# A change to a kernel

A Trainium2 kernel in raw Bass. Each change is traced through the code before it is run; then its result is given, and at the end why.

## The inputs

The reference program's inputs, by name, type and shape:

~~~text
x: float32 [4, 1024, 256]
ctx_1024: float32 [4, 154, 256]
g_xattn: float32 [1]
g_ffn: float32 [1]
L0_xattn_w_sim: float32 [768]
L0_xattn_b_sim: float32 [1]
L0_xattn_W_qv: float32 [1024, 256]
L0_xattn_b_qv: float32 [256]
L0_ffn_w_gate: float32 [768, 256]
L0_ffn_w_up: float32 [768, 256]
L0_ffn_w_down: float32 [256, 768]
~~~

## The kernel

This version passes the check below. Parts that the changes do not touch are left out, as marked.

~~~python
from contextlib import ExitStack
import concourse.bass as bass
from concourse import mybir
from concourse.alu_op_type import AluOpType as ALU
F32 = mybir.dt.float32
F32R = mybir.dt.float32r
F16 = mybir.dt.float16
BF16 = mybir.dt.bfloat16
I16 = mybir.dt.int16
U16 = mybir.dt.uint16
I32 = mybir.dt.int32
ACT = mybir.ActivationFunctionType
AX = mybir.AxisListType
RMAX = bass.bass_isa.ReduceOp.max
ds = bass.ds
P = 128
B, S, D = 4, 1024, 256
J = 154
JP = J // 2
FF = 768
KD = D // P
KF = FF // P
TOK = B * S
TB = S // P
NP = TB // 2
PT = 2 * P
HALF = TOK // 2
NU = 2 * KF
CH = 512
NC = TOK // CH
CD = 256
ND = TOK // CD
SLOTS = 4
QB = 32
NB = FF * D // P // QB
WE = FF * D // P
QMAX = 32767.0
EPS = 1e-12
LN_EPS = 1e-5
COLS = 320
W_SCALE = 2.0 ** 11
def build(nc, x, ctx, g_xattn, g_ffn, w_sim, b_sim, w_qv, b_qv, w_gate, w_up, w_down, out):
    x1_dram = nc.dram_tensor("x1_scratch", (TOK, D), F32, kind="Internal").ap()
    base = -(-nc.sbuf_base // 64) * 64
    top = [base]
    def region(size):
        at = top[0]
        top[0] += -(-size // 32) * 32
        assert top[0] <= nc.sbuf_usable_end, (top[0], nc.sbuf_usable_end)
        return [at, at + size]
    def place(where, name, shape, dt, size_of={F32: 4, F32R: 4, I32: 4, F16: 2, BF16: 2, I16: 2, U16: 2}):
        n = size_of[dt]
        for k in shape[1:]:
            n *= k
        at = where[0]
        where[0] += -(-n // 32) * 32
        assert where[0] <= where[1], (name, where)
        return nc.alloc_sbuf_tensor_at(name, shape, dt, offset=at)
# ... lines 59 to 66 left out
    def copy_of(r):
        return [r[0], r[1]]
# ... lines 69 to 71 left out
    def col(n=1):
        used[0] += n
        assert used[0] <= COLS
        return cols[:, used[0] - n:used[0]]
# ... lines 76 to 84 left out
    wuh = place(a, "wuh", [P, KD, FF], F16)
    wul = place(a, "wul", [P, KD, FF], F16)
# ... lines 87 to 124 left out
    w2b = place(a, "w2b", [P, KD, P], F32)
    wcol = place(a, "wcol", [P, 3 * KD], F32)
# ... lines 127 to 134 left out
    ones = place(a, "ones", [P, P], F32)
# ... lines 136 to 158 left out
    ps = [nc.alloc_psum_tensor(f"ps{i}", [P, 4, 512], F32) for i in range(2)]
# ... lines 160 to 168 left out
    with ExitStack() as stack:
        def sem(name):
            return stack.enter_context(nc.semaphore(name))
# ... lines 172 to 179 left out
        sd0_rdy, iota_rdy, pid_ps, pid_rdy, ident_rdy, mhalf_rdy, ones_rdy, rows_ps, tanh_rdy, bs_rdy, w2b_rdy = map(
            sem, ("sd0_rdy", "iota_rdy", "pid_ps", "pid_rdy", "ident_rdy", "mhalf_rdy", "ones_rdy", "rows_ps", "tanh_rdy", "bs_rdy", "w2b_rdy"))
        wcol_ps, wcol_rdy, txb_rdy = map(sem, ("wcol_ps", "wcol_rdy", "txb_rdy"))
# ... lines 183 to 201 left out
        xqi0_rdy, xqi_rdy, xh0_rdy, xh_rdy, xq_rdy, unit_ps, gm_done = map(
            sem, ("xqi0_rdy", "xqi_rdy", "xh0_rdy", "xh_rdy", "xq_rdy", "unit_ps", "gm_done"))
        half_free = [sem("half0_free"), sem("half1_free")]
        gbank_ps, ubank0_ps, ubank_ps, aubank_rdy = map(sem, ("gbank_ps", "ubank0_ps", "ubank_ps", "aubank_rdy"))
        gqv_rdy, gqa_rdy, gqp_rdy, sqv_rdy, sqp_rdy = map(sem, ("gqv_rdy", "gqa_rdy", "gqp_rdy", "sqv_rdy", "sqp_rdy"))
        ag_rdy, sig_rdy, p_rdy, pq_rdy, au_rdy, o_rdy = map(
            sem, ("ag_rdy", "sig_rdy", "p_rdy", "pq_rdy", "au_rdy", "o_rdy"))
# ... lines 209 to 214 left out
        def unit(t, k, hf):
            return t[:, ds(k, 1), hf * HALF:(hf + 1) * HALF].rearrange("p a n -> p (a n)")
        def half_of(t, u):
            return t[:, u // 2, (u % 2) * HALF:(u % 2 + 1) * HALF]
        def bank_of(q):
            return slice(q * CH, (q + 1) * CH)
        def ps_half(hf):
            return ps[hf][:].rearrange("p a n -> p (a n)")
        LAG = 7
        N = B * NP
        W_AT = [10, 14, 17]
        SCALES_AT = [9, 13, 15]
        VALUES_AT = [12, 16, 18]
        NORMS_AT = [12, 18, 20]
        NF = 2 * NP
        WARM = 24
        HC = P + D
        TURNS = [(0, 0), (0, 1), (0, 2), (1, 0), (1, 1), (1, 2), (2, 0), (2, 1), (2, 2)]
        TURN_AT = {19: (0, 1, 2), 20: (3, 4, 5), 21: (6, 7, 8)}
        L = N - 1
        w_banks = [hT_bank, s_bank, a_bank]
        def w_part(m, q, low):
            if m == 2:
                return (wdh, wdl)[low][:, 2 * q:2 * q + 2, :].rearrange("p k n -> p (k n)")
            return ((wgh, wgl), (wuh, wul))[m][low][:, :, q * D:(q + 1) * D]
        def w_seen(m, q):
            return w_banks[q] if m == 2 else w_banks[q].rearrange("p (k n) -> p k n", k=KD)
        def place_of(n):
            return n // NP, n % NP, (n // NP) % 2
        def last_f(t):
            return f_bank[1][:, 0:D] if t == 0 else hq_bank[:, 0:D]
        def down_ps(par):
            return ps[0][:, par * (CD // P):(par + 1) * (CD // P), 0:D]
        def ge(eng, s, n):
            if not isinstance(n, int) or n > 0:
                eng.wait_ge(s, n)
        def wait_h(eng, n):
            if n < NF:
                eng.wait_ge(hv_rdy, n + 1)
            else:
                eng.wait_ge(ha_norm_rdy, n - NF + 1)
        def plain(eng):
            eng.sem_inc(passed, 1)
        @block.sync
        def _(sp):
# ... lines 260 to 277 left out
            sp.wait_ge(x1_out, 16 * B)
            sp.wait_ge(unit_ps, 3 * NU)
            sp.wait_ge(o_rdy, NU + 1)
            for i in range(SLOTS):
                sp.dma_start(xo[:, i], x1_v[:, 2 * i:2 * i + 2, :]).then_inc(xo_in[i], 16)
            def store(g, i):
                sp.wait_ge(fin_rdy, g * SLOTS + i + 1)
                sp.dma_start(out_v[:, ds((g * SLOTS + i) * 2, 2), :], xo[:, i]).then_inc(out_out[i], 16)
# ... lines 286 to 303 left out
            def row_std(n):
                pool.wait_ge(vp_done, n + 1)
                q = slice((2 * n) % (2 * TB), (2 * n) % (2 * TB) + 2)
                pool.tensor_tensor(rstd[:, q], vp[:, q], mhalf[:, 0:2], ALU.pow).then_inc(rstd_rdy, 1)
            def y_std(n):
                pool.wait_ge(vp2_done, n + 1)
                ge(pool, y_rdy, n)
                pool.tensor_tensor(rstd2, vp2, mhalf[:, 0:2], ALU.pow).then_inc(pow2_done, 1)
                pool.wait_ge(pow2_done, n + 1)
                pool.tensor_tensor(nmr2, nm2, rstd2, ALU.mult).then_inc(rstd2_rdy, 1)
            def y_std_last():
                pool.wait_ge(y_rdy, L)
                for t in range(2):
                    pool.wait_ge(l_vp_done, t + 1)
                    pool.tensor_tensor(rstd2[:, t:t + 1], vp2[:, t:t + 1], mhalf[:, 0:1], ALU.pow).then_inc(l_rstd_rdy, 1)
            def weight_q(m, i):
                if i == 0:
                    pool.wait_ge(wri_rdy, m + 1)
                n = slice(i * NB // 2, (i + 1) * NB // 2)
                wm = wr[:, m, :].rearrange("p (n k) -> p n k", k=QB)[:, n, :]
                pool.tensor_tensor(wm, wm, wri[:, m % 2, n].unsqueeze(2).broadcast_to([P, NB // 2, QB]), ALU.mult).then_inc(wq_rdy, 1)
            def weight_n(m):
                pool.wait_ge(wqf_rdy, m + 1)
                wm = wr[:, m, :].rearrange("p (n k) -> p n k", k=QB)
                pool.tensor_tensor(wm, wm, wsc[:, m % 2].unsqueeze(2).broadcast_to([P, NB, QB]), ALU.mult).then_inc(wn_rdy, 1)
            def row_weigh(b):
                par = b % 2
                pool.wait_ge(eb_rdy, b + 1)
                for t in range(TB // 2, TB):
                    i_ = pool.tensor_scalar(h[:, par, t, :], h[:, par, t, :], eb[:, t:t + 1], 1.0, ALU.mult, ALU.mult)
                i_.then_inc(hp_rdy, 1)
            def row_pair(b):
                par = b % 2
                pool.wait_ge(hp_rdy, b + 1)
                pool.tensor_tensor(h[:, par, 4:6, :], h[:, par, 4:6, :], h[:, par, 6:8, :], ALU.add).then_inc(hsum_rdy, 1)
            def row_add(b):
                par = b % 2
                pool.wait_ge(ha_rdy, b + 1)
                pool.tensor_tensor(h[:, par, 0:2, :], h[:, par, 0:2, :], h[:, par, 2:4, :], ALU.add).then_inc(hsum_rdy, 1)
                pool.wait_ge(hsum_rdy, 3 * b + 2)
                pool.tensor_tensor(h[:, par, 0:2, :], h[:, par, 0:2, :], h[:, par, 4:6, :], ALU.add).then_inc(hsum_rdy, 1)
                pool.wait_ge(hsum_rdy, 3 * b + 3)
                pool.tensor_tensor(h[:, par, 0, :], h[:, par, 0, :], h[:, par, 1, :], ALU.add).then_inc(hs_rdy, 1)
            def bias_x(n):
                wait_h(pool, n)
                if n == 0:
                    pool.wait_ge(txb_rdy, 1)
                x_ = xa[:, 2 * n:2 * n + 2, :]
                pool.tensor_tensor(x_, x_, txb[:].unsqueeze(1).broadcast_to([P, 2, D]), ALU.add).then_inc(xb_rdy, 1)
# ... lines 353 to 383 left out
            def over_all(n):
                pool.wait_ge(loc_rdy, n)
                pool.partition_all_reduce(c_all[:, n:n + 1], c_loc[:, n:n + 1], P, RMAX).then_inc(all_rdy, 1)
            def gate_int(u):
                pool.tensor_scalar(half_of(gq, u), half_of(hid, u), c_cg, 1.0, ALU.mult, ALU.mult).then_inc(gqp_rdy, 1)
            def sigmoid_int(u):
                pool.wait_ge(sig_rdy, u + 1)
                pool.wait_ge(p_rdy, u)
                pool.tensor_scalar(sq[0][:], half_of(hid, u), 65536.0, 1.0, ALU.mult, ALU.mult).then_inc(sqp_rdy, 1)
# ... lines 393 to 403 left out
        def _(pe):
            def turn_context(b):
                pe.wait_ge(cx_in[b], 16)
                ge(pe, ngm_rdy, b - 1)
                ge(pe, hc_rdy, b - 2)
                ge(pe, cbi_rdy, b)
                for k in range(2):
                    for d in range(KD):
                        tr = pe.transpose(m_bank[:, d * J + k * JP:d * J + (k + 1) * JP],
                                          cx[b][0:JP, k, d * P:(d + 1) * P], ident[0:JP, 0:JP])
                tr.then_inc(cxT_ps, 1)
            def context_bias(b):
                pe.wait_ge(cxT_rdy, b + 1)
                ge(pe, hc_rdy, b - 1)
                for d in range(KD):
                    mm = pe.matmul(m_bank[:, 0:J], w2b[:, d, :], cxT[:, d, :], start=(d == 0), stop=(d == KD - 1))
                mm.then_inc(cbi_ps, 1)
            def turn_h(n):
                b, s, par = place_of(n)
                wait_h(pe, n)
                ge(pe, hT_rdy, n)
                for d in range(KD):
                    for t in range(2):
                        tr = pe.transpose(hT_bank[:, d * PT + t * P:d * PT + (t + 1) * P],
                                          h[:, par, 2 * s + t, d * P:(d + 1) * P], ident[:])
                tr.then_inc(hT_ps, 1)
# ... lines 430 to 442 left out
            def turn_a(n):
                pe.wait_ge(a_rdy, n + 1)
                ge(pe, aT_rdy, n)
                for k in range(2):
                    for t in range(2):
                        tr = pe.transpose(a_bank[0:JP, k * PT + t * P:k * PT + (t + 1) * P],
                                          sc[:, n % 3, t, k * JP:(k + 1) * JP], ident[:])
                tr.then_inc(at_ps, 1)
            def attend(n):
                b, s, par = place_of(n)
                pe.wait_ge(aT_rdy, n + 1)
                ge(pe, hqT_rdy, n)
                for d in range(KD):
                    for k in range(2):
                        mm = pe.matmul(hq_bank[:, d * PT:(d + 1) * PT], cx[b][0:JP, k, d * P:(d + 1) * P],
                                       aT[0:JP, n % 3, k, :], start=k == 0, stop=k == 1)
                mm.then_inc(hq_ps, 1)
# ... lines 460 to 493 left out
            def project_rest(b):
                n, par = b * NP, b % 2
                pe.wait_ge(we_rdy, b + 1)
                for t in range(2):
                    q = slice(t * P, (t + 1) * P)
                    o_ = f_bank[n % 2][:, t * D:(t + 1) * D]
                    for d in range(KD):
                        mm = pe.matmul(o_, hT[:, par, d, q], we[:, par, d, :], start=False, stop=t == 1 and d == KD - 1)
                mm.then_inc(f_ps, 1)
            def turn_y(n):
                pe.wait_ge(y_rdy, n + 1)
                ge(pe, yT_rdy, n)
                for d in range(KD):
                    for t in range(2):
                        tr = pe.transpose(y_bank[:, d * PT + t * P:d * PT + (t + 1) * P],
                                          yb[:, n % 2, t, d * P:(d + 1) * P], ident[:])
                tr.then_inc(yT_ps, 1)
            def turn_y_last(t):
                pe.wait_ge(l_y_rdy, t + 1)
                ge(pe, yT_rdy, L)
                for d in range(KD):
                    tr = pe.transpose((y_bank if t == 0 else hq_bank)[:, d * P:(d + 1) * P],
                                      yb[:, L % 2, t, d * P:(d + 1) * P], ident[:])
                tr.then_inc(l_yT_ps, 1)
            def keep_warm(n):
                for i in range(n):
                    pe.matmul(f_bank[0], wgh[:, 0, 0:P], wgl[:, 0, 0:CH], start=True, stop=True)
            def batch_max(b):
                pe.wait_ge(diag_rdy, b + 1)
                pe.wait_ge(cbi_rdy, min(b + 2, B))
                pe.matmul(m_bank[:, 0:P], ones[:], diag[:], start=True, stop=True).then_inc(m_ps, 1)
            def batch_cols(b):
                pe.wait_ge(hs_rdy, b + 1)
                pe.wait_ge(cxT_rdy, min(b + 3, B))
                for d in range(KD):
                    pe.matmul(m_bank[:, HC + d:HC + d + 1], h[:, b % 2, 0, d * P:(d + 1) * P], ones[:, 0:1], start=True, stop=True)
                pe.matmul(m_bank[:, HC + KD:HC + KD + 1], ones[:], c_es, start=True, stop=True).then_inc(hc_ps, 1)
            def weight_max(m):
                pe.wait_ge(wdiag_rdy, m + 1)
                pe.wait_ge(nm_rdy, min(W_AT[m], N))
                pe.matmul(s_bank[:, 3 * P:4 * P], ones[:], wdiag[:], start=True, stop=True).then_inc(wm_ps, 1)
            def turn_w(i):
                m, q = TURNS[i]
                pe.wait_ge(wn_rdy, m + 1)
                if i == 0:
                    pe.wait_ge(hT_rdy, N)
                    pe.wait_ge(hq_ps, N)
                elif i == 1:
                    pe.wait_ge(nm_rdy, N)
                    pe.wait_ge(wall_rdy, 3)
                elif i == 2:
                    pe.wait_ge(aT_rdy, N)
                else:
                    pe.wait_ge(wt_rdy, i - 2)
                for j in range(2):
                    for k in range(2):
                        at = (2 * q + j) * D + k * P if m < 2 else k * FF + (2 * q + j) * P
                        to = k * D + j * P if m < 2 else j * D + k * P
                        tr = pe.transpose(w_banks[q][:, to:to + P], wr[:, m, at:at + P], ident[:])
                tr.then_inc(wt_ps, 1)
            pe.wait_ge(iota_rdy, 1)
            pe.matmul(hq_bank[:, 0:1], diag[0:1, :], ones[0:1, 0:1], start=True, stop=True).then_inc(pid_ps, 1)
            pe.wait_ge(ident_rdy, 1)
            pe.wait_ge(wsim_in, 16)
            pe.transpose(f_bank[0][:, 0:3 * KD], wrow[:], ident[0:3 * KD, 0:3 * KD]).then_inc(wcol_ps, 1)
            pe.wait_ge(small_in, 16 * 4)
            pe.matmul(f_bank[1][:, 0:D], ones[0:1, :], row[0:1, 0:D], start=True, stop=True)
            pe.matmul(f_bank[1][:, D:D + 3], ones[0:1, :], row[0:1, D:D + 3], start=True, stop=True).then_inc(rows_ps, 1)
            turn_context(0)
            turn_h(0)
            pe.wait_ge(w2b_rdy, KD)
            context_bias(0)
            score(0)
            turn_h(1)
            score(1)
            turn_h(2)
            turn_a(0)
            turn_h(3)
            score(2)
            for m in range(3, N + LAG):
                b, s = m // NP, m % NP
                late = s == 3 and b < B
                if m == N:
                    score(m - 1)
                if LAG <= m and not late:
                    project(m - LAG, b - 1 if s == 1 and b < B else None)
                if LAG <= m and late:
                    project_first(b - 1)
                if 3 < m < N:
                    turn_h(m)
                if s == 3 and b + 1 < B:
                    turn_context(b + 1)
                if 3 < m < N:
                    score(m - 1)
# ... lines 588 to 614 left out
            pe.wait_ge(hc_rdy, B)
            pe.matmul(m_bank[:, 0:P], ones[:], diag[:], start=True, stop=True).then_inc(ym_ps, 1)
            keep_warm(10)
            def hidden_unit(k, hf, wh, wl, done, first, bank_ps=None):
                pe.wait_ge(half_free[hf], k + 1 + done)
                for q in range(4):
                    c = 4 * hf + q
                    n = slice(c * CH, (c + 1) * CH)
                    for d in range(KD):
                        if first:
                            pe.wait_ge(xh0_rdy if c == 0 and d == 0 else xh_rdy, 1 if c == 0 else c + 1)
                        for w_ in (wh, wl):
                            pe.matmul(ps[hf][:, q, :], w_[:, d, ds(k * P, P)], xh[:, d, n],
                                      start=d == 0 and w_ is wh, stop=False)
                    if first:
                        pe.wait_ge(xq_rdy, c + 1)
                    for d in range(KD):
                        mm = pe.matmul(ps[hf][:, q, :], wh[:, d, ds(k * P, P)], xl[:, d, n],
                                       start=False, stop=d == KD - 1)
                    if bank_ps is not None and q < 3:
                        mm.then_inc(bank_ps, 1)
                mm.then_inc(unit_ps, 1)
            def hidden(wh, wl, done, first, bank_ps, bank0_ps=None):
                with pe.Fori(0, KF - 1) as k:
                    for hf in range(2):
                        hidden_unit(k, hf, wh, wl, done, first)
                hidden_unit(KF - 1, 0, wh, wl, done, first, bank0_ps)
                hidden_unit(KF - 1, 1, wh, wl, done, first, bank_ps)
            pe.wait_ge(wt_rdy, 9)
            hidden(wgh, wgl, 0, True, gbank_ps)
            hidden(wuh, wul, KF, False, None)
            hidden(wuh, wul, 2 * KF, False, ubank_ps, ubank0_ps)
            def down(c, par):
                pe.wait_ge(oh_rdy, c + 1)
                ge(pe, fin_rdy, c - 1)
                for low in (False, True):
                    if low:
                        pe.wait_ge(os_rdy, c + 1)
                    for t in range(CD // P):
                        q = slice(t * P, (t + 1) * P)
                        for k in range(KF):
                            for o_, w_ in ((ol, wdh),) if low else ((oh, wdh), (oh, wdl)):
                                mm = pe.matmul(down_ps(par)[:, t], o_[:, par, k, q], w_[:, k, :],
                                               start=not low and k == 0 and w_ is wdh, stop=low and k == KF - 1)
                mm.then_inc(dn_ps, 1)
            def down_first():
                for g in range(3):
                    pe.wait_ge(oh0_rdy if g < 2 else oh_rdy, g + 1 if g < 2 else 1)
                    for t in range(CD // P):
                        for k in range(2 * g, 2 * g + 2):
                            for w_ in (wdh, wdl):
                                pe.matmul(down_ps(0)[:, t], oh[:, 0, k, t * P:(t + 1) * P], w_[:, k, :],
                                          start=k == 0 and w_ is wdh, stop=False)
                pe.wait_ge(os_rdy, 1)
                for t in range(CD // P):
                    for k in range(KF):
                        mm = pe.matmul(down_ps(0)[:, t], ol[:, 0, k, t * P:(t + 1) * P], wdh[:, k, :],
                                       start=False, stop=k == KF - 1)
                mm.then_inc(dn_ps, 1)
            def down_last():
                par = (ND - 1) % 2
                pe.wait_ge(oh_rdy, ND)
                pe.wait_ge(fin_rdy, ND - 2)
                for t in range(CD // P):
                    q = slice(t * P, (t + 1) * P)
                    for k in range(KF):
                        for w_ in (wdh, wdl):
                            pe.matmul(down_ps(par)[:, t], oh[:, par, k, q], w_[:, k, :], start=k == 0 and w_ is wdh, stop=False)
                    pe.wait_ge(os_rdy, ND)
                    for k in range(KF):
                        mm = pe.matmul(down_ps(par)[:, t], ol[:, par, k, q], wdh[:, k, :], start=False, stop=k == KF - 1)
                    mm.then_inc(dnl_ps if t == 0 else dn_ps, 1)
            pe.wait_ge(half_free[0], 3 * KF + 1)
            for i in range(WARM):
                pe.matmul(ps[0][:, i % 4, :], wdh[:, 0, 0:P], wdl[:, 0:2, :].rearrange("p k n -> p (k n)"), start=True, stop=True)
            down_first()
            for i in range(1, SLOTS):
                down(i, i % 2)
            with pe.Fori(1, ND // SLOTS - 1) as g:
                for i in range(SLOTS):
                    down(g * SLOTS + i, i % 2)
            for i in range(SLOTS - 1):
                down(ND - SLOTS + i, i % 2)
            down_last()
        @block.scalar
        def _(act):
            act.dma_start(wrow[:], wsim_v).then_inc(wsim_in, 16)
            act.dma_start(row[0:1, 0:D], b_qv.rearrange("(a n) -> a n", a=1)).then_inc(small_in, 16)
            for n, s in enumerate((g_xattn, g_ffn, b_sim)):
                act.dma_start(row[0:1, D + n:D + n + 1], s.rearrange("(a n) -> a n", a=1)).then_inc(small_in, 16)
            act.preload_act_table(ACT.Sqrt)
            act.wait_ge(vp_done, 1)
            act.activation(sd0, vp[:, 0:2], ACT.Sqrt).then_inc(sd0_rdy, 1)
            def norm_x(n):
                b, s, par = place_of(n)
                act.wait_ge(nmr_rdy, n - NF + 1)
                ge(act, hc_ps, b - 1)
                for t in range(2 * s, 2 * s + 2):
                    c = par * TB + t
                    a_ = act.activation(h[:, par, t, :], xa[:, b * TB + t, :], ACT.Identity,
                                        bias=nmr[:, c:c + 1], scale=rstd[:, c:c + 1])
                a_.then_inc(ha_norm_rdy, 1)
            def turned_h(n):
                b, s, par = place_of(n)
                act.wait_ge(hT_ps, n + 1)
                ge(act, f_ps, n - 2 * NP + 1)
                act.activation(hT[:, par, :, s * PT:(s + 1) * PT], hT_bank.rearrange("p (d n) -> p d n", d=KD),
                               ACT.Copy).then_inc(hT_rdy, 1)
            def exps(n):
                b, s, par = place_of(n)
                act.wait_ge(nm_rdy, n + 1)
                for t in range(2):
                    c = par * TB + 2 * s + t
                    a_ = act.activation(sc[:, n % 3, t, :], sc[:, n % 3, t, :], ACT.Exp, bias=nm[:, c:c + 1], scale=-1.0,
                                        accum_out=rs[:, c:c + 1])
                a_.then_inc(exp_rdy, 1)
            def normed(n):
                b, s, par = place_of(n)
                act.wait_ge(ri_rdy, n + 1)
                for t in range(2):
                    c = par * TB + 2 * s + t
                    a_ = act.activation(sc[:, n % 3, t, :], sc[:, n % 3, t, :], ACT.Copy, scale=ri[:, c:c + 1])
                a_.then_inc(a_rdy, 1)
            def turned_a(n):
                b, s, par = place_of(n)
                act.wait_ge(at_ps, n + 1)
                ge(act, hq_ps, n - 2)
                act.activation(aT[0:JP, n % 3, :, :],
                               a_bank[0:JP, :].rearrange("p (k n) -> p k n", k=2), ACT.Copy).then_inc(aT_rdy, 1)
            def attended(n):
                b, s, par = place_of(n)
                act.wait_ge(hq_ps, n + 1)
                ge(act, f_ps, n - 2 * NP + 1)
                act.activation(hqT[:, par, :, s * PT:(s + 1) * PT], hq_bank.rearrange("p (d n) -> p d n", d=KD),
                               ACT.Copy).then_inc(hqT_rdy, 1)
            def norm_y(n):
                act.wait_ge(rstd2_rdy, n + 1)
                ge(act, yT_ps, n - 1)
                for t in range(2):
                    a_ = act.activation(yb[:, n % 2, t, :], xa[:, 2 * n + t, :], ACT.Identity, bias=nmr2[:, t:t + 1], scale=rstd2[:, t:t + 1])
                a_.then_inc(y_rdy, 1)
            def turned_y(n):
                act.wait_ge(yT_ps, n + 1)
                act.activation(yT[:, :, n * PT:(n + 1) * PT], y_bank.rearrange("p (d n) -> p d n", d=KD),
                               ACT.Copy).then_inc(yT_rdy, 1)
            def norm_y_last(t):
                act.wait_ge(l_xc_rdy, 2 * t + 2)
                act.wait_ge(l_rstd_rdy, t + 1)
                act.activation(yb[:, L % 2, t, :], yb[:, L % 2, t, :], ACT.Copy, scale=rstd2[:, t:t + 1]).then_inc(l_y_rdy, 1)
            def turned_y_last():
                norm_y_last(0)
                norm_y_last(1)
                for t in range(2):
                    act.wait_ge(l_yT_ps, t + 1)
                    at = L * PT + t * P
                    y_ = act.activation(yT[:, :, at:at + P], (y_bank if t == 0 else hq_bank)[:, 0:D].rearrange("p (d n) -> p d n", d=KD),
                                        ACT.Copy)
                y_.then_inc(yT_rdy, 1)
            def turned_context(b):
                act.wait_ge(cxT_ps, b + 1)
                ge(act, cbi_ps, b)
                act.activation(cxT[:], m_bank[:, 0:2 * J].rearrange("p (d j) -> p d j", d=KD), ACT.Copy).then_inc(cxT_rdy, 1)
            def context_k(b):
                act.wait_ge(cxT_rdy, b + 1)
                ge(act, sc_ps, NP * (b - 1))
                for d in range(KD):
                    a_ = act.activation(cp[:, b % 2, d, :], cxT[:, d, :], ACT.Identity, bias=wcol[:, d:d + 1],
                                        scale=wcol[:, 2 * KD + d:2 * KD + d + 1])
                a_.then_inc(cp_rdy, 1)
            def batch_exp(b):
                c = (b % 2) * TB
                act.wait_ge(ngm_rdy, b + 1)
                ge(act, hc_ps, b)
                act.activation(eb, nm[:, c:c + TB], ACT.Exp, bias=c_ngm, scale=-1.0, accum_out=c_es).then_inc(eb_rdy, 1)
            def row_weigh(b):
                act.wait_ge(eb_rdy, b + 1)
                for t in range(TB // 2):
                    a_ = act.activation(h[:, b % 2, t, :], h[:, b % 2, t, :], ACT.Copy, scale=eb[:, t:t + 1])
                a_.then_inc(ha_rdy, 1)
            def weight_f(m):
                act.wait_ge(wqi_rdy, m + 1)
                act.activation(wr[:, m, :], wqi[:], ACT.Copy).then_inc(wqf_rdy, 1)
            def turned_w(i):
                m, q = TURNS[i]
                act.wait_ge(wt_ps, i + 1)
                act.activation(w_part(m, q, 0), w_seen(m, q), ACT.Copy).then_inc(wth_rdy, 1)
            turned_context(0)
            act.wait_ge(wcol_rdy, 1)
            context_k(0)
            turned_h(0)
            act.preload_act_table(ACT.Exp)
            act.wait_ge(bs_rdy, 1)
            act.activation(c_t2, c_g3[:, 0:2], ACT.Tanh).then_inc(tanh_rdy, 1)
            turned_h(1)
            exps(0)
            turned_h(2)
            normed(0)
            exps(1)
            turned_a(0)
            turned_h(3)
            normed(1)
            for m in range(3, N + LAG):
                b, s = m // NP, m % NP
                if LAG < m and m != VALUES_AT[2] + 1:
                    norm_y(m - LAG - 1)
                if 3 < m < N:
                    turned_h(m)
                if s == 3 and b + 1 < B:
                    turned_context(b + 1)
                if s == 1 and 1 < b < B:
                    batch_exp(b - 1)
                if m == N:
                    exps(m - 1)
                if NF <= m + 1 < N and s < 3:
                    norm_x(m + 1)
                if 3 <= m <= N + 1:
                    turned_a(m - 2)
                if m == N:
# ... lines 833 to 839 left out
                if 3 <= m <= N:
                    normed(m - 1)
                if s == 1 and b == 1:
                    batch_exp(b - 1)
# ... lines 844 to 856 left out
            act.wait_ge(scales, 1)
            act.activation(xqi[:, 0, 1], yT[:, 1, 0:CH], ACT.Copy, scale=c_ix).then_inc(xqi_rdy, 1)
            for c in range(1, NC):
                ge(act, xq_rdy, c - 1)
                act.activation(xqi[:, c % 2], yT[:, :, c * CH:(c + 1) * CH], ACT.Copy, scale=c_ix).then_inc(xqi_rdy, 1)
            act.wait_ge(x1_out, 16 * B)
            with act.Fori(0, KF - 1) as k:
                for hf in range(2):
                    act.wait_ge(unit_ps, k * 2 + hf + 1)
                    act.activation(unit(hid, k, hf), ps_half(hf), ACT.Copy).then_inc(half_free[hf], 1)
            act.preload_act_table(ACT.Sigmoid)
            act.wait_ge(gm_done, NU - 1)
            act.activation(half_of(hid, NU - 2), ps_half(0), ACT.Copy).then_inc(half_free[0], 1)
            for q in range(4):
                act.wait_ge(gm_done, NU + q)
                a_ = act.activation(half_of(hid, NU - 1)[:, bank_of(q)], ps[1][:, q, :], ACT.Copy)
            a_.then_inc(half_free[1], 1)
            act.wait_ge(scales, 2)
            def gate_int(u):
                act.activation(half_of(gq, u), half_of(hid, u), ACT.Copy, scale=c_cg).then_inc(gqa_rdy, 1)
            def gate_sigmoid(u):
                if u == 0:
                    act.wait_ge(gqv_rdy, 1)
                    act.wait_ge(ag_rdy, 1)
                elif u == 1 or u % 2 == 0:
                    act.wait_ge(gqa_rdy, 1 + u // 2)
                else:
                    act.wait_ge(gqp_rdy, u // 2)
                act.activation(half_of(hid, u), half_of(gq, u), ACT.Sigmoid, scale=c_sg).then_inc(sig_rdy, 1)
            def gate_abs(u):
                ge(act, p_rdy, u - 1)
                act.activation(ag[:, u % 2, :], half_of(gq, u), ACT.Abs).then_inc(ag_rdy, 1)
            act.activation(ag[:, 0, :], half_of(hid, 0), ACT.Abs, scale=c_cg).then_inc(ag_rdy, 1)
            gate_sigmoid(0)
            for u in range(1, NU):
# ... lines 892 to 895 left out
            def first_up(u):
                act.wait_ge(scales, 3)
                act.wait_ge(unit_ps, 2 * NU + u + 1)
                act.wait_ge(p_rdy, NU - 1 + u)
                act.activation(au[:, u, :], ps_half(u), ACT.Abs, scale=c_cu).then_inc(au_rdy, 1)
            def product_int(k, hf):
                ge(act, o_rdy, k * 2 + hf - 1)
                act.activation(pq[hf][:], unit(hid, k, hf), ACT.Copy, scale=c_cp).then_inc(pq_rdy, 1)
            def up_int(k, hf):
                act.wait_ge(unit_ps, 2 * NU + k * 2 + hf + 1)
                plain(act)
                act.activation(au[:, hf, :], ps_half(hf), ACT.Abs, scale=c_cu).then_inc(au_rdy, 1)
            first_up(0)
            act.wait_ge(scales, 4)
            act.activation(pq[0][:], half_of(hid, 0), ACT.Copy, scale=c_cp).then_inc(pq_rdy, 1)
            first_up(1)
            act.activation(pq[1][:], half_of(hid, 1), ACT.Copy, scale=c_cp).then_inc(pq_rdy, 1)
            with act.Fori(1, KF - 1) as k:
                for hf in range(2):
# ... lines 915 to 917 left out
            for q in range(4):
                act.wait_ge(ubank0_ps if q < 3 else unit_ps, q + 1 if q < 3 else 3 * NU - 1)
                a_ = act.activation(au[:, 0, bank_of(q)], ps[0][:, q, :], ACT.Abs, scale=c_cu)
            a_.then_inc(au_rdy, 1)
            product_int(KF - 1, 1)
            for q in range(4):
                act.wait_ge(ubank_ps if q < 3 else unit_ps, q + 1 if q < 3 else 3 * NU)
                act.activation(au[:, 1, bank_of(q)], ps[1][:, q, :], ACT.Abs,
                               scale=c_cu).then_inc(aubank_rdy if q < 3 else au_rdy, 1)
            def gate_sign(c):
                sg = gq[:, :, ds(c * CD, CD)].bitcast(BF16)
                act.activation(sg, sg, ACT.Sign).then_inc(sgn_rdy, 1)
# ... lines 930 to 933 left out
            def product_q(c, par):
                ge(act, os_rdy, c - 1)
                act.activation(oq[:, par], hid[:, :, ds(c * CD, CD)], ACT.Copy, scale=c_co).then_inc(oqa_rdy, 1)
            for g in range(1, 3):
                k = slice(2 * g, 2 * g + 2)
                act.activation(oq[:, 0, k], hid[:, k, 0:CD], ACT.Copy, scale=c_co).then_inc(oq0_rdy if g < 2 else oqa_rdy, 1)
            for i in range(1, SLOTS):
                product_q(i, i % 2)
# ... lines 942 to 951 left out
        def _(dve):
            done = [0]
            def link(ins):
                done[0] += 1
                ins.then_inc(chain, 1)
                dve.wait_ge(chain, done[0])
            def stats(n):
                b, s, par = place_of(n)
                for t in range(2 * s, 2 * s + 2):
                    dve.bn_stats(st[:, t % 2, :], xa[:, b * TB + t, :]).then_inc(bn_done, 1)
                dve.wait_ge(bn_done, 2 * n + 2)
                for t in range(2 * s, 2 * s + 2):
                    mv_ = dve.bn_aggr(mv[:, par, t, :], st[:, t % 2, :])
                mv_.then_inc(mv_done, 1)
                dve.wait_ge(mv_done, n + 1)
                q = slice(par * TB + 2 * s, par * TB + 2 * s + 2)
                dve.tensor_scalar(vp[:, q], mv[:, par, 2 * s:2 * s + 2, 1], LN_EPS, None, ALU.add).then_inc(vp_done, 1)
            def norm_x(n):
                b, s, par = place_of(n)
                ge(dve, rstd_rdy, n)
                for t in range(2 * s, 2 * s + 2):
                    c = par * TB + t
                    i_ = dve.tensor_scalar(h[:, par, t, :], xa[:, b * TB + t, :], mv[:, par, t, 0:1], rstd[:, c:c + 1],
                                           ALU.subtract, ALU.mult)
                i_.then_inc(hv_rdy, 1)
            def row_shift(n):
                b, s, par = place_of(n)
                dve.wait_ge(rstd_rdy, n)
                q = slice(par * TB + 2 * s, par * TB + 2 * s + 2)
                dve.scalar_tensor_tensor(nmr[:, q], mv[:, par, 2 * s:2 * s + 2, 0], -1.0, rstd[:, q], ALU.mult, ALU.mult).then_inc(nmr_rdy, 1)
            def context_bias(b):
                dve.wait_ge(cbi_ps, b + 1)
                dve.tensor_scalar(cbi[:, b % 2, :], m_bank[:, 0:J], c_bs, None, ALU.add).then_inc(cbi_rdy, 1)
            def scored(n):
                b, s, par = place_of(n)
                dve.wait_ge(sc_ps, n + 1)
                if s == 0:
                    dve.wait_ge(cbi_rdy, b + 1)
                ge(dve, at_ps, n - 2)
                for t in range(2):
                    c = par * TB + 2 * s + t
                    i_ = dve.tensor_tensor_reduce(sc[:, n % 3, t, :], s_bank[:, t * J:(t + 1) * J], cbi[:, par, :], -1.0,
                                                  3.4e38, ALU.add, ALU.min, nm[:, c:c + 1])
                i_.then_inc(nm_rdy, 1)
            def normed(n):
                b, s, par = place_of(n)
                c = par * TB + 2 * s
                dve.wait_ge(exp_rdy, n + 1)
                dve.reciprocal(ri[:, c:c + 2], rs[:, c:c + 2]).then_inc(ri_rdy, 1)
            def attended(n):
                b, s, par = place_of(n)
                q = slice(s * PT, (s + 1) * PT)
                dve.wait_ge(hqT_rdy, n + 1)
                dve.wait_ge(hT_rdy, n + 1)
                ge(dve, f_ps, n - 2 * NP + 1)
                dve.tensor_tensor(prT[:, par, :, q], hqT[:, par, :, q], hT[:, par, :, q], ALU.mult).then_inc(pr_rdy, 1)
# ... lines 1008 to 1029 left out
                def last_stats(t):
                    x_ = xa[:, 2 * L + t, :]
                    dve.wait_ge(l_f_ps, t + 1)
                    i_ = dve.scalar_tensor_tensor(x_, last_f(t), c_tx, x_, ALU.mult, ALU.add)
                    i_.then_inc(l_x1_rdy if t == 0 else x1_rdy, 1)
                    dve.wait_ge(l_x1_rdy if t == 0 else x1_rdy, 1 if t == 0 else N)
                    dve.bn_stats(st[:, t, :], x_).then_inc(l_bn_done, 1)
                    dve.wait_ge(l_bn_done, t + 1)
                    dve.bn_aggr(mv2[:, t, :], st[:, t, :]).then_inc(l_mv_done, 1)
                    dve.wait_ge(l_mv_done, t + 1)
                    dve.tensor_scalar(vp2[:, t:t + 1], mv2[:, t, 1:2], LN_EPS, None, ALU.add).then_inc(l_vp_done, 1)
                def last_centred(t):
                    if t == 0:
                        dve.wait_ge(yT_ps, L - 1)
                    dve.tensor_scalar(yb[:, L % 2, t, :], xa[:, 2 * L + t, :], mv2[:, t, 0:1], None, ALU.subtract).then_inc(l_xc_rdy, 1)
                    dve.wait_ge(l_xc_rdy, 2 * t + 1)
                    dve.tensor_reduce(c_lm[:, t:t + 1], yb[:, L % 2, t, :], AX.X, ALU.max,
                                      apply_absolute_value=True).then_inc(l_xc_rdy, 1)
# ... lines 1048 to 1054 left out
            def max_y(n):
                dve.wait_ge(y_rdy, n + 1)
                dve.tensor_reduce(ymx[:, n:n + 1], yb[:, n % 2].rearrange("p t d -> p (t d)"), AX.X, ALU.max,
                                  apply_absolute_value=True).then_inc(ym_done, 1)
            def batch_max(b):
                c = (b % 2) * TB
                dve.wait_ge(nm_rdy, b * NP + NP)
                dve.tensor_reduce(c_m1, nm[:, c:c + TB], AX.X, ALU.min).then_inc(m1_rdy, 1)
                dve.wait_ge(m1_rdy, b + 1)
                dve.tensor_scalar(diag[:], ident[:], c_m1, None, ALU.mult).then_inc(diag_rdy, 1)
            def batch_shift(b):
                dve.wait_ge(m_ps, b + 1)
                dve.tensor_reduce(c_ngm, m_bank[:, 0:P], AX.X, ALU.min).then_inc(ngm_rdy, 1)
# ... lines 1068 to 1080 left out
            WS, WU = 3, 3
            def wlink(i, ins):
                ins.then_inc(wchain, 1)
                dve.wait_ge(wchain, i + 1)
            def ulink(i, ins):
                ins.then_inc(uchain, 1)
                dve.wait_ge(uchain, i + 1)
            def weight_scales(m):
                dve.wait_ge(wffn_in[m], 16)
                ge(dve, wn_rdy, m - 1)
                ws, wi = wsc[:, m % 2], wri[:, m % 2]
                wlink(WS * m, dve.tensor_reduce(ws, wr[:, m, :].rearrange("p (n k) -> p n k", k=QB),
                                              AX.X, ALU.max, apply_absolute_value=True))
                wlink(WS * m + 1, dve.tensor_scalar(ws, ws, 1.0 / 7.0, EPS, ALU.mult, ALU.max))
                wlink(WS * m + 2, dve.tensor_reduce(c_sm, ws, AX.X, ALU.max))
                ge(dve, wm_ps, m)
                dve.tensor_scalar(wdiag[:], ident[:], c_sm, None, ALU.mult).then_inc(wdiag_rdy, 1)
                dve.reciprocal(wi, ws).then_inc(wri_rdy, 1)
            def weight_unit(m):
                dve.wait_ge(wm_ps, m + 1)
                dve.tensor_reduce(c_sa, s_bank[:, 3 * P:4 * P], AX.X, ALU.max).then_inc(wall_rdy, 1)
                dve.wait_ge(wall_rdy, m + 1)
                ulink(WU * m, dve.tensor_scalar(c_pw.bitcast(I32), c_sa.bitcast(I32), 0x7F800000, None, ALU.bitwise_and))
                ulink(WU * m + 1, dve.reciprocal(c_wt, c_pw))
                dve.tensor_scalar(c_dn[:, m:m + 1], c_pw, 1.0 / W_SCALE, None, ALU.mult)
                ulink(WU * m + 2, dve.tensor_scalar(wsc[:, m % 2], wsc[:, m % 2], c_wt, W_SCALE, ALU.mult, ALU.mult))
            def weight_values(m):
                dve.wait_ge(wq_rdy, 2 * m + 2)
                dve.tensor_scalar(wqi[:], wr[:, m, :], 7.0, -8.0, ALU.min, ALU.max).then_inc(wqi_rdy, 1)
            def weight_part(i):
                m, q = TURNS[i]
                dve.wait_ge(wth_rdy, i + 1)
                dve.tensor_tensor(w_part(m, q, 1), w_seen(m, q), w_part(m, q, 0), ALU.subtract).then_inc(wt_rdy, 1)
            dve.memset(ones[:], 1.0).then_inc(ones_rdy, 1)
            dve.memset(diag[:, 0:1], 0.0).then_inc(ones_rdy, 1)
            for i in range(7):
                dve.wait_ge(ones_rdy, 2 + i)
                dve.tensor_scalar(diag[:, 1 << i:2 << i], diag[:, 0:1 << i], float(1 << i), None,
                                  ALU.add).then_inc(ones_rdy if i < 6 else iota_rdy, 1)
            dve.wait_ge(pid_ps, 1)
            dve.tensor_copy(c_pid, hq_bank[:, 0:1]).then_inc(pid_rdy, 1)
            dve.wait_ge(pid_rdy, 1)
            dve.tensor_scalar(ident[:], diag[:], c_pid, None, ALU.is_equal).then_inc(ident_rdy, 1)
            dve.wait_ge(wcol_ps, 1)
            dve.tensor_copy(wcol[:], f_bank[0][:, 0:3 * KD]).then_inc(wcol_rdy, 1)
            dve.wait_ge(wcol_rdy, 1)
            for d in range(KD):
                dve.tensor_scalar(w2b[:, d, :], ones[:], wcol[:, KD + d:KD + d + 1], None, ALU.mult).then_inc(w2b_rdy, 1)
            dve.wait_ge(x0_in[0], 16)
            stats(0)
            dve.wait_ge(sd0_rdy, 1)
            link(dve.reciprocal(rs0, sd0))
            link(dve.tensor_tensor(nt0, rs0, rs0, ALU.mult))
            link(dve.scalar_tensor_tensor(nu0, nt0, -0.5, vp[:, 0:2], ALU.mult, ALU.mult))
            link(dve.scalar_tensor_tensor(rstd[:, 0:2], nu0, 1.5, rs0, ALU.add, ALU.mult))
            norm_x(0)
            dve.wait_ge(x0_in[1], 16)
            stats(1)
            dve.wait_ge(rows_ps, 1)
            dve.tensor_copy(c_g3, f_bank[1][:, D:D + 3]).then_inc(bs_rdy, 1)
            dve.wait_ge(x0_in[2], 16)
            stats(2)
            norm_x(1)
            dve.wait_ge(bs_rdy, 1)
            context_bias(0)
            scored(0)
            norm_x(2)
            dve.wait_ge(x0_in[3], 16)
            stats(3)
            normed(0)
            scored(1)
            norm_x(3)
            dve.wait_ge(xr_in[0], 16)
            stats(4)
            normed(1)
            scored(2)
            norm_x(4)
            stats(5)
            normed(2)
            dve.wait_ge(tanh_rdy, 1)
            dve.tensor_scalar(txb[:], f_bank[1][:, 0:D], c_tx, None, ALU.mult).then_inc(txb_rdy, 1)
            for m in range(3, N + LAG - 1):
# ... lines 1163 to 1181 left out
                if m == N:
                    normed(m - 1)
                    batch_shift(b - 1)
                if LAG <= m and not late:
# ... lines 1186 to 1215 left out
            def largest(n, counts, m):
                dve.wait_ge(*counts)
                dve.tensor_reduce(c_loc[:, n:n + 1], m, AX.X, ALU.max).then_inc(loc_rdy, 1)
            def overall(n):
                dve.wait_ge(all_rdy, n)
                return c_all[:, n:n + 1]
# ... lines 1222 to 1251 left out
            link(dve.tensor_scalar(c_ft, c_tf, c_dn[:, 2:3], None, ALU.mult))
            with dve.Fori(0, KF - 1) as k:
                for hf in range(2):
                    dve.wait_ge(half_free[hf], k + 2)
                    dve.tensor_reduce(gmx[:, ds(k * 2 + hf, 1)], unit(hid, k, hf), AX.X, ALU.max,
                                      apply_absolute_value=True).then_inc(gm_done, 1)
            dve.wait_ge(unit_ps, NU - 1)
            dve.tensor_reduce(gmx[:, NU - 2:NU - 1], ps_half(0), AX.X, ALU.max, apply_absolute_value=True).then_inc(gm_done, 1)
            for q in range(4):
                dve.wait_ge(gbank_ps if q < 3 else unit_ps, q + 1 if q < 3 else NU)
                dve.tensor_reduce(gmx[:, NU - 1 + q:NU + q], ps[1][:, q, :], AX.X, ALU.max,
                                  apply_absolute_value=True).then_inc(gm_done, 1)
# ... lines 1264 to 1273 left out
            def up_max(u):
                dve.wait_ge(unit_ps, NU + u + 1)
                dve.tensor_reduce(umx[:, u:u + 1], ps_half(u % 2), AX.X, ALU.max,
                                  apply_absolute_value=True).then_inc(half_free[u % 2], 1)
            def sigmoid_int(u):
                dve.wait_ge(sig_rdy, u + 1)
                ge(dve, p_rdy, u - 1)
                dve.tensor_scalar(sq[u % 2][:], half_of(hid, u), 65536.0, None, ALU.mult).then_inc(sqv_rdy, 1)
            def gated_max(u):
                if u == 0 or u % 2 == 1:
                    dve.wait_ge(sqv_rdy, 1 + (u + 1) // 2)
                else:
                    dve.wait_ge(sqp_rdy, u // 2)
                dve.wait_ge(ag_rdy, u + 1)
                dve.tensor_tensor_reduce(half_of(hid, u), ag[:, u % 2, :], sq[u % 2][:], 1.0, 0.0,
                                         ALU.mult, ALU.max, pmx[:, u:u + 1]).then_inc(p_rdy, 1)
            for u in range(NU):
                up_max(u)
                if u == NU - 1:
                    dve.wait_ge(half_free[1], 2 * KF + 1)
                    largest(2, (half_free[0], 2 * KF + 1), umx)
                if u == 0 or u % 2 == 1:
                    sigmoid_int(u)
                if u == NU - 1:
                    v = overall(2)
                    link(dve.tensor_scalar(c_su, v, c_kuq, EPS, ALU.mult, ALU.max))
                    link(dve.reciprocal(c_ru, c_su))
                    dve.tensor_scalar(c_cu, c_ru, c_ku, None, ALU.mult).then_inc(scales, 1)
                gated_max(u)
            largest(3, (p_rdy, NU), pmx)
            def product_sign(u):
                k, hf = u // 2, u % 2
                g_ = gq[:, k, hf * HALF:(hf + 1) * HALF]
                dve.wait_ge(au_rdy, u + 1)
                dve.tensor_tensor(g_.bitcast(BF16), g_, ps_half(hf), ALU.mult).then_inc(half_free[hf], 1)
            def product_max(u):
                k, hf = u // 2, u % 2
                dve.wait_ge(au_rdy, u + 1)
                dve.wait_ge(pq_rdy, u + 1)
                dve.tensor_tensor_reduce(hid[:, k, hf * HALF:(hf + 1) * HALF], pq[hf][:], au[:, hf, :], 1.0, 0.0,
                                         ALU.mult, ALU.max, omx[:, u:u + 1]).then_inc(o_rdy, 1)
            def last_product_max(part):
                n = slice(part * HALF // 2, (part + 1) * HALF // 2)
                dve.wait_ge(pq_rdy, NU)
                dve.wait_ge(aubank_rdy if part == 0 else au_rdy, 2 if part == 0 else NU)
                if part == 1:
                    dve.wait_ge(aubank_rdy, 3)
                dve.tensor_tensor_reduce(half_of(hid, NU - 1)[:, n], pq[1][:, n], au[:, 1, n], 1.0, 0.0,
                                         ALU.mult, ALU.max, omx[:, NU - 1 + part:NU + part]).then_inc(o_rdy, 1)
            v = overall(3)
            link(dve.tensor_scalar(c_sp, v, c_kpq, EPS, ALU.mult, ALU.max))
            link(dve.reciprocal(c_rp, c_sp))
            dve.tensor_scalar(c_cp, c_rp, c_kp, None, ALU.mult).then_inc(scales, 1)
            for u in range(NU - 1):
                product_sign(u)
# ... lines 1329 to 1341 left out
            def last_product_sign(part):
                at = part * HALF // 2
                g_ = gq[:, KF - 1, HALF + at:HALF + at + HALF // 2]
                dve.wait_ge(au_rdy, NU)
                dve.tensor_tensor(g_.bitcast(BF16), g_, ps[1][:, 2 * part:2 * part + 2, :].rearrange("p a n -> p (a n)"),
                                  ALU.mult)
            def signed(c, par):
                sg = gq[:, :, ds(c * CD, CD)].bitcast(BF16)
                dve.wait_ge(oqa_rdy, c + 1)
                dve.wait_ge(sgn_rdy, c + 1)
                dve.tensor_tensor(oq[:, par], oq[:, par], sg, ALU.mult).then_inc(oqs_rdy, 1)
                dve.wait_ge(oqs_rdy, c + 1)
                ge(dve, dn_ps, c - 1)
                dve.tensor_copy(oh[:, par], oq[:, par]).then_inc(oh_rdy, 1)
                dve.wait_ge(oh_rdy, c + 1)
                dve.tensor_tensor(ol[:, par], oq[:, par], oh[:, par], ALU.subtract).then_inc(os_rdy, 1)
            def final(g, i):
                dve.wait_ge(dn_ps, g * SLOTS + i + 1)
                dve.wait_ge(xo_in[i], g * 16 + 16)
                y_ = xo[:, i]
                dve.scalar_tensor_tensor(y_, down_ps(i % 2), c_fin, y_, ALU.mult, ALU.add).then_inc(fin_rdy, 1)
# ... lines 1363 to 1380 left out
            def final_last():
                i = SLOTS - 1
                dve.wait_ge(xo_in[i], 16 * (ND // SLOTS))
                for t in range(CD // P):
                    dve.wait_ge(dnl_ps if t == 0 else dn_ps, 1 if t == 0 else ND)
                    dve.scalar_tensor_tensor(xo[:, i, t], down_ps(i % 2)[:, t], c_fin, xo[:, i, t],
                                             ALU.mult, ALU.add).then_inc(finl_rdy if t == 0 else fin_rdy, 1)
# ... lines 1388 to 1404 left out
_INS = ["x", "ctx_1024", "g_xattn", "g_ffn", "L0_xattn_w_sim", "L0_xattn_b_sim", "L0_xattn_W_qv", "L0_xattn_b_qv",
        "L0_ffn_w_gate", "L0_ffn_w_up", "L0_ffn_w_down"]
def kernel(**inputs):
# ... lines 1408 to 1412 left out
    for name in _INS:
        v = _np.ascontiguousarray(inputs[name])
        arrays[f"in_{name}"] = v
        args.append(nc.dram_tensor(f"in_{name}", v.shape, mybir.dt.from_np(v.dtype), kind="ExternalInput").ap())
    out = nc.dram_tensor("out_dram", (B, S, D), F32, kind="ExternalOutput").ap()
# ... lines 1418 to 1421 left out
~~~

## The check

Each version is built for the chip and then run in the instruction-level simulator with its race detector on. The run must end, and the outputs must be finite and agree with the reference within bounds. A version can fail by a data race, a semaphore race, a deadlock, NaN or inf, wrong values, a read of memory that it has not written, or a refusal by the build. The simulator fills memory that was never written with NaN and refuses most reads of bytes that still belong to an earlier tile.

## Change 1, to the kernel above

~~~diff
--- before.py
+++ after.py
@@ -634,16 +634,25 @@
                     if bank_ps is not None and q < 3:
                         mm.then_inc(bank_ps, 1)
                 mm.then_inc(unit_ps, 1)
-            def hidden(wh, wl, done, first, bank_ps, bank0_ps=None):
+            def hidden(wh, wl, done, first, bank_ps):
                 with pe.Fori(0, KF - 1) as k:
                     for hf in range(2):
                         hidden_unit(k, hf, wh, wl, done, first)
-                hidden_unit(KF - 1, 0, wh, wl, done, first, bank0_ps)
+                hidden_unit(KF - 1, 0, wh, wl, done, first)
                 hidden_unit(KF - 1, 1, wh, wl, done, first, bank_ps)
             pe.wait_ge(wt_rdy, 9)
             hidden(wgh, wgl, 0, True, gbank_ps)
             hidden(wuh, wul, KF, False, None)
-            hidden(wuh, wul, 2 * KF, False, ubank_ps, ubank0_ps)
+            hidden_unit(0, 0, wuh, wul, 2 * KF, False)
+            hidden_unit(0, 1, wuh, wul, 2 * KF, False)
+            with pe.Fori(1, KF - 1) as k:
+                for hf in range(2):
+                    pe.wait_ge(au_rdy, k * 2 + hf - 1)
+                    hidden_unit(k, hf, wuh, wul, 2 * KF, False)
+            pe.wait_ge(au_rdy, NU - 3)
+            hidden_unit(KF - 1, 0, wuh, wul, 2 * KF, False, ubank0_ps)
+            pe.wait_ge(au_rdy, NU - 2)
+            hidden_unit(KF - 1, 1, wuh, wul, 2 * KF, False, ubank_ps)
             def down(c, par):
                 pe.wait_ge(oh_rdy, c + 1)
                 ge(pe, fin_rdy, c - 1)
@@ -685,6 +694,7 @@
                         mm = pe.matmul(down_ps(par)[:, t], ol[:, par, k, q], wdh[:, k, :], start=False, stop=k == KF - 1)
                     mm.then_inc(dnl_ps if t == 0 else dn_ps, 1)
             pe.wait_ge(half_free[0], 3 * KF + 1)
+            pe.wait_ge(au_rdy, NU - 1)
             for i in range(WARM):
                 pe.matmul(ps[0][:, i % 4, :], wdh[:, 0, 0:P], wdl[:, 0:2, :].rearrange("p k n -> p (k n)"), start=True, stop=True)
             down_first()
@@ -1304,7 +1314,7 @@
             def product_sign(u):
                 k, hf = u // 2, u % 2
                 g_ = gq[:, k, hf * HALF:(hf + 1) * HALF]
-                dve.wait_ge(au_rdy, u + 1)
+                dve.wait_ge(unit_ps, 2 * NU + u + 1)
                 dve.tensor_tensor(g_.bitcast(BF16), g_, ps_half(hf), ALU.mult).then_inc(half_free[hf], 1)
             def product_max(u):
                 k, hf = u // 2, u % 2
~~~

### Trace

**Step 1. The diff, hunk by hunk.** Constants: KF = 6, NU = 12.
- Hunk 1: `hidden` loses `bank0_ps`. The third pass (units u = 0..11, `done` = 12) is written out, with `pe.wait_ge(au_rdy, ...)` before units 2..11. It touches `ps[0]`, `ps[1]`, `half_free`, `unit_ps`, `ubank0_ps`, `ubank_ps`, `au_rdy`.
- Hunk 2: `pe.wait_ge(au_rdy, NU - 1)` before the WARM matmuls into `ps[0]`.
- Hunk 3: `product_sign(u)` on VectorE waits on `unit_ps >= 2 * NU + u + 1` instead of `au_rdy >= u + 1`. It reads `ps_half(hf)`, rewrites `gq`, increments `half_free[hf]`.

**Step 2. Does hunk 1 keep the same matmuls?** The two remaining `hidden` calls passed `bank0_ps=None`, so the argument `hidden_unit` receives is unchanged. The third pass still issues (0,0), (0,1), k = 1..4 in the loop, then (5,0) with `ubank0_ps` and (5,1) with `ubank_ps`. `unit_ps` runs 25..36 as before. No new operand or buffer appears, and the loop waits use an expression in `k` of the same form as `k + 1 + done`.

**Step 3. The counts of `au_rdy`.** ScalarE increments it once per unit: `first_up(0)` gives 1, `first_up(1)` gives 2, `up_int` one per call, the `ps[0]` bank loop one at its end, the `ps[1]` bank loop one at q = 3. The calls of `up_int` stand in lines 915 to 917, which are left out. The existing wait `au_rdy >= NU` in `last_product_sign` fits a total of 12, so unit u brings the count to u + 1.

The PE waits against that:
- k = 1, hf = 0 (u = 2): 1, the ScalarE read of unit 0 in `ps[0]`.
- k = 1, hf = 1 (u = 3): 2, unit 1 in `ps[1]`.
- k = 3, hf = 0 (u = 6): 5, unit 4.
- k = 4, hf = 1 (u = 9): 8, unit 7.
- u = 10: NU - 3 = 9, unit 8. u = 11: NU - 2 = 10, unit 9.
- WARM: 11, unit 10, the last reader of `ps[0]` on ScalarE.

Each value names the previous unit in the same half. The overwrite of a half is ordered after ScalarE's read by these waits, and after VectorE's read by `half_free[hf] >= k + 13`. That write-after-read hazard is closed.

**Step 4. Can the new PE waits deadlock?** The read of unit u - 2 on ScalarE needs `unit_ps >= 2 * NU + u - 1`, given by a PE unit already issued. Before the change the PE waited for `half_free` from `product_sign(u - 2)`, which itself waited `au_rdy >= u - 1`. The new waits make explicit a dependency that was transitive, so no cycle is added. A single engine increments `au_rdy`, and the skill states ScalarE's queue is strict FIFO, so each value has one meaning.

**Step 5. What the removed wait ordered.** `dve.wait_ge(au_rdy, u + 1)` did three things for `product_sign(u)`:
- (a) PE's write of unit u finished before VectorE reads it;
- (b) `half_free` implied ScalarE's read was finished;
- (c) VectorE's read of `ps_half(hf)` came after ScalarE's read of the same four banks.

(a) is replaced by `unit_ps >= 25 + u`, incremented by the unit's last matmul. The Trainium skill, "TensorE: Matmul & The Clock Gate", states matmuls complete in program order, so the increment covers all four banks. (b) is replaced in Step 3. Is (c) replaced?

**Step 6. Unit 0.** ScalarE `first_up(0)`: waits `scales >= 3`, `unit_ps >= 25`, `p_rdy >= 11`, then `act.activation(au[:, u, :], ps_half(u), ACT.Abs, ...)`. VectorE `product_sign(0)` follows `largest(3, (p_rdy, NU), pmx)`, `overall(3)` and the fourth `scales` increment, then waits `unit_ps >= 25` and reads `ps_half(0)`. None of the printed VectorE waits before it names `au_rdy` or anything ScalarE signals after `first_up(0)`. ScalarE's read does not wait for `half_free[0]` either. The two reads of all four banks of `ps[0]`, 128 partitions, have no semaphore between them. In time they may miss each other, since VectorE first spends `gated_max(11)` and the all-reduce, but nothing enforces it.

**Step 7. Unit 1.** `first_up(1)` waits `unit_ps >= 26` and `p_rdy >= 12`, and stands behind the `pq[0]` activation released by `scales >= 4`. `product_sign(1)` waits `unit_ps >= 26`. The rest of that VectorE loop body (lines 1329 to 1341) is left out. Even if `product_max(0)` runs between, its waits are `au_rdy >= 1` and `pq_rdy >= 1`, both met before `first_up(1)` starts. So ScalarE begins its 2048-column read of `ps[1]` right after `pq[0]` completes, while VectorE, released by the same `pq_rdy`, reaches `product_sign(1)` shortly after or earlier. Unordered again, and close in time.

**Step 8. Middle and last units.** u = 6: `up_int(3, 0)` waits `unit_ps >= 31`; `product_sign(6)` waits `unit_ps >= 31`. One increment releases both readers of `ps[0]`. A wait on `au_rdy >= 7` exists only in `product_max(6)`, for `au`, and ScalarE's printed waits (`o_rdy` two units back) do not cover `product_sign(6)`. u = 10: VectorE waits `unit_ps >= 35` and reads banks 0..3 of `ps[0]`; ScalarE's q = 3 read waits the same value, 3 * NU - 1 = 35. Bank 3 is released to both together.

**Step 9. Are two reads harmless?** In SBUF they would be. The Trainium skill, "PSUM — Partial Sum Buffer", states that two engines on one bank and quadrant at once raise `PSUM_COLLISION`, that ScalarE-read against VectorE-read is included, and that colliding readers mostly receive wrong data. Both operands span all quadrants of the same four banks. This is a PSUM bank conflict.

**Step 10. Remaining places.** `g_` in `gq`: its last ScalarE readers are `gate_sigmoid(u)` and `gate_abs(u)`, and `gated_max(u)` waits on `ag_rdy` and, through `sqv_rdy` or `sqp_rdy`, on `sig_rdy`. VectorE has waited `p_rdy >= NU` before `product_sign(0)`, so the in-place rewrite stays ordered. `last_product_sign` keeps `au_rdy >= NU`, so unit 11 is unaffected. `product_max` keeps its own `au_rdy` wait, so `au` is read after it is written.

**Step 11. Forecast.** The build should accept the change, the counts match, and no cycle forms. The one fault is the loss of ordering between ScalarE's `Abs` read and VectorE's `product_sign` read of the same PSUM banks, present for units 0 to 10 on every schedule as a missing edge, and released by a common increment from unit 2 on. The run is expected to fail on a PSUM bank conflict in the third hidden pass. A pass would need the detector to let read-against-read on one bank through.

Verdict before the run: it fails with a data race (chance of passing: 17 in 100).

### Result

The version failed with a data race.

~~~text
PsumBankConflict: PSUM bank conflict (core 0): DVE READ(ps0) and the earlier Activation READ(ps0) both use PSUM bank 0, partitions 0-31, and nothing orders them: the earlier instruction is Activation instruction #282 and engine DVE is only synchronized with Activation instructions through #281.
Prior Instruction I-2940 : ACT Activation wait:S[p_rdy]>=11 out=[dt.int16@au_64_set:[[4096, 128], [1, 2048]]] in=[dt.float32@ps0_set:[[2048, 128], [1, 2048]], 0, dt.float32@cols_50_set+277:[[320, 128], [1, 1]], 0] func=ActivationFunctionType.Abs  update:S[au_rdy]++1
Current Instruction I-4070 : DVE TensorTensor wait:S[unit_ps]>=25 out=[dt.bfloat16@gq_52_set:[[24576, 128], [1, 2048]]] in=[dt.int16@gq_52_set:[[24576, 128], [1, 2048]], dt.float32@ps0_set:[[2048, 128], [1, 2048]]] op=AluOpType.mult  update:S[half0_free]++1
~~~

## Why change 1 failed

Another version passed the same check. Against the failing version (the hunks that bear on the fault; 4 others are left out):

~~~diff
--- before.py
+++ after.py
@@ -634,25 +634,16 @@
                     if bank_ps is not None and q < 3:
                         mm.then_inc(bank_ps, 1)
                 mm.then_inc(unit_ps, 1)
-            def hidden(wh, wl, done, first, bank_ps):
+            def hidden(wh, wl, done, first, bank_ps, bank0_ps=None):
                 with pe.Fori(0, KF - 1) as k:
                     for hf in range(2):
                         hidden_unit(k, hf, wh, wl, done, first)
-                hidden_unit(KF - 1, 0, wh, wl, done, first)
+                hidden_unit(KF - 1, 0, wh, wl, done, first, bank0_ps)
                 hidden_unit(KF - 1, 1, wh, wl, done, first, bank_ps)
             pe.wait_ge(wt_rdy, 9)
             hidden(wgh, wgl, 0, True, gbank_ps)
             hidden(wuh, wul, KF, False, None)
-            hidden_unit(0, 0, wuh, wul, 2 * KF, False)
-            hidden_unit(0, 1, wuh, wul, 2 * KF, False)
-            with pe.Fori(1, KF - 1) as k:
-                for hf in range(2):
-                    pe.wait_ge(au_rdy, k * 2 + hf - 1)
-                    hidden_unit(k, hf, wuh, wul, 2 * KF, False)
-            pe.wait_ge(au_rdy, NU - 3)
-            hidden_unit(KF - 1, 0, wuh, wul, 2 * KF, False, ubank0_ps)
-            pe.wait_ge(au_rdy, NU - 2)
-            hidden_unit(KF - 1, 1, wuh, wul, 2 * KF, False, ubank_ps)
+            hidden(wuh, wul, 2 * KF, False, ubank_ps, ubank0_ps)
             def down(c, par):
                 pe.wait_ge(oh_rdy, c + 1)
                 ge(pe, fin_rdy, c - 1)
@@ -694,7 +685,6 @@
                         mm = pe.matmul(down_ps(par)[:, t], ol[:, par, k, q], wdh[:, k, :], start=False, stop=k == KF - 1)
                     mm.then_inc(dnl_ps if t == 0 else dn_ps, 1)
             pe.wait_ge(half_free[0], 3 * KF + 1)
-            pe.wait_ge(au_rdy, NU - 1)
             for i in range(WARM):
                 pe.matmul(ps[0][:, i % 4, :], wdh[:, 0, 0:P], wdl[:, 0:2, :].rearrange("p k n -> p (k n)"), start=True, stop=True)
             down_first()
@@ -1314,7 +1304,7 @@
             def product_sign(u):
                 k, hf = u // 2, u % 2
                 g_ = gq[:, k, hf * HALF:(hf + 1) * HALF]
-                dve.wait_ge(unit_ps, 2 * NU + u + 1)
+                dve.wait_ge(au_rdy, u + 1)
                 dve.tensor_tensor(g_.bitcast(BF16), g_, ps_half(hf), ALU.mult).then_inc(half_free[hf], 1)
             def product_max(u):
                 k, hf = u // 2, u % 2
~~~

The cause is the changed wait in `product_sign`: `dve.wait_ge(unit_ps, 2 * NU + u + 1)`.

For u = 0 both readers of `ps_half(0)` wait on the PE for 2·12 + 0 + 1 = 25. I-2940, the `Abs` in `first_up(0)`, also waits `p_rdy >= 11`, reads `ps0` and increments `au_rdy`. I-4070, `product_sign(0)`, reads the same banks without waiting on that increment. VectorE is synchronized with Activation only through #281, and the `Abs` is #282.

The deciding rule is that two engines must be ordered on one PSUM bank and quadrant, even when both only read. It comes from the Trainium skill, "PSUM — Partial Sum Buffer", and the message agrees. The added PE waits on `au_rdy` order the next overwrite after ScalarE's read, but they do not order the two readers.

Both reads stand in the passing kernel, where `dve.wait_ge(au_rdy, u + 1)` protected them. The passing version restores that line, which cures the fault, since `au_rdy` fires when the `Abs` completes. It drops the PE waits because `half_free` again implies ScalarE's read.

A chip would be harmed whenever the reads overlap in time: that page reports `PSUM_COLLISION`, status 1004 and mostly wrong data (not run).

The trace in hindsight. One sentence of Step 8 is too wide: a wait on `au_rdy >= 7` stands only in `product_max(6)` on VectorE, but the changed PE loop also waits for 4·2 + 0 − 1 = 7 at k = 4, hf = 0. That wait orders the overwrite by unit 8, not the two readers of unit 6, so the step's conclusion holds. Step 5 isolated the lost ordering (c). Step 6 decided the case: it named the reported pair, `first_up(0)` and `product_sign(0)` on `ps[0]`, with `unit_ps >= 25` and `p_rdy >= 11` as printed. Step 9 supplied the rule.

The result settles Step 11's doubt: the detector rejects read against read on one bank. Step 6's doubt about overlap in time stays open for the chip.

Steps 3, 7 and 8 rested on left-out lines (the `up_int` calls and the VectorE loop body). Their values 26, 31 and 35 recount correctly, but conflicts at units 1 to 10 are not run. The restored wait covers those units too.

To carry over. When a wait on another reader's semaphore is replaced by a wait on the producer's, list every ordering the old wait gave. If ScalarE and VectorE both read one PSUM bank and quadrant, a semaphore must still order the two reads.
